# Start the local-attention input load before the last residual pair is stored, and interleave head 1's normalisation with head 0's score copies

A Trainium2 kernel in raw Bass, reviewed for correctness before it was run.

## The reference

~~~python
import numpy as np
import jax
import jax.numpy as jnp
def _softmax(x, axis=-1):
    return jax.nn.softmax(x, axis=axis)
def _gelu(x):
    return jax.nn.gelu(x, approximate=True)
def _silu(x):
    return jax.nn.silu(x)
def _sigmoid(x):
    return jax.nn.sigmoid(x)
def _layernorm(x, axis=-1, eps=1e-05):
    m = jnp.mean(x, axis=axis, keepdims=True)
    v = jnp.var(x, axis=axis, keepdims=True)
    return (x - m) / jnp.sqrt(v + eps)
def _scatter_add(tgt, idx, src, axis=0):
    return tgt.at[idx].add(src)
def _segment_sum(src, seg, n):
    return jax.ops.segment_sum(src, seg, n)
kernel_name = 'mk_conv_preact_d2_conv_nchw256_r4_98800e'
def setup_inputs(seed: int=0):
    np.random.seed(seed)
    _w = jnp.asarray
    def _rec_inputs():
        import jax
        import jax.numpy as jnp
        _gk = jax.random.key(seed)
        x = -8.268e-05 + 0.9999 * jax.random.normal(jax.random.fold_in(_gk, 1), (16, 64, 56, 56), jnp.float32)
        return x
    x = _rec_inputs()
    def _L0_conv_setup():
        import jax, jax.numpy as jnp
        import numpy as np
        B, C, H, W = (16, 64, 56, 56)
        HEADS, DH, WS = (16, 16, 7)
        EPS = 1e-06
        key = jax.random.key(seed)
        k1, k2, k3 = jax.random.split(key, 3)
        return {'x': jax.random.normal(k1, (B, C, H, W), jnp.float32), 'bn_gamma': jnp.ones((C,), jnp.float32), 'bn_beta': jnp.zeros((C,), jnp.float32), 'bn_mean': jnp.zeros((C,), jnp.float32), 'bn_var': jnp.ones((C,), jnp.float32), 'qk_w': jax.random.normal(k2, (2 * C, C), jnp.float32) * 0.02, 'v_w': jax.random.normal(k3, (C, C), jnp.float32) * 0.02}
    _L0_conv_all = _L0_conv_setup()
    _L0_conv_in = {k: v for k, v in _L0_conv_all.items() if k in ('bn_gamma', 'bn_beta', 'bn_mean', 'bn_var', 'qk_w', 'v_w')}
    del _L0_conv_all
    def _L1_conv_setup():
        import jax, jax.numpy as jnp
        import numpy as np
        KSIZE = 5
        PAD = 2
        DILATE = 1
        STRIDE = 1
        NHEADS = 8
        def extract_patches(x, ksize=KSIZE, pad=PAD, dilate=DILATE, stride=STRIDE):
            N, D, H, W = x.shape
            xp = jnp.pad(x, ((0, 0), (0, 0), (pad, pad), (pad, pad)))
            Ho = (H + 2 * pad - dilate * (ksize - 1) - 1) // stride + 1
            Wo = (W + 2 * pad - dilate * (ksize - 1) - 1) // stride + 1
            slices = []
            for i in range(ksize):
                for j in range(ksize):
                    r0, c0 = (i * dilate, j * dilate)
                    slices.append(xp[:, :, r0:r0 + (Ho - 1) * stride + 1:stride, c0:c0 + (Wo - 1) * stride + 1:stride])
            return jnp.stack(slices, axis=2)
        key = jax.random.key(seed)
        k1, k2 = jax.random.split(key)
        N, D, H, W = (8, 64, 56, 56)
        outC = 64
        x = jax.random.normal(k1, (N, D, H, W), dtype=jnp.float32)
        w_out = jax.random.normal(k2, (outC, D), dtype=jnp.float32) * (1.0 / np.sqrt(D))
        b_out = jnp.zeros((outC,), dtype=jnp.float32)
        return {'x': x, 'w_out': w_out, 'b_out': b_out}
    _L1_conv_all = _L1_conv_setup()
    _L1_conv_in = {k: v for k, v in _L1_conv_all.items() if k in ('w_out', 'b_out')}
    del _L1_conv_all
    return {'x': x, 'L0_conv_bn_gamma': _L0_conv_in['bn_gamma'], 'L0_conv_bn_beta': _L0_conv_in['bn_beta'], 'L0_conv_bn_mean': _L0_conv_in['bn_mean'], 'L0_conv_bn_var': _L0_conv_in['bn_var'], 'L0_conv_qk_w': _L0_conv_in['qk_w'], 'L0_conv_v_w': _L0_conv_in['v_w'], 'L1_conv_w_out': _L1_conv_in['w_out'], 'L1_conv_b_out': _L1_conv_in['b_out']}
def reference(x, L0_conv_bn_gamma, L0_conv_bn_beta, L0_conv_bn_mean, L0_conv_bn_var, L0_conv_qk_w, L0_conv_v_w, L1_conv_w_out, L1_conv_b_out):
    import jax
    import jax.numpy as jnp
    def _L0_conv_ref(x, bn_gamma, bn_beta, bn_mean, bn_var, qk_w, v_w):
        import jax, jax.numpy as jnp
        import numpy as np
        B, C, H, W = (16, 64, 56, 56)
        HEADS, DH, WS = (16, 16, 7)
        EPS = 1e-06
        Bb, Cc, Hh, Ww = x.shape
        scale = DH ** (-0.5)
        inv = bn_gamma / jnp.sqrt(bn_var + EPS)
        xn = (x - bn_mean[:, None, None]) * inv[:, None, None] + bn_beta[:, None, None]
        n1, n2 = (Hh // WS, Ww // WS)
        t = xn.reshape(Bb, Cc, WS, n1, WS, n2).transpose(0, 3, 5, 2, 4, 1)
        tok = t.reshape(Bb * n1 * n2, WS * WS, Cc)
        qk = (tok @ qk_w.T).reshape(-1, WS * WS, 2, HEADS, DH)
        q = qk[:, :, 0].transpose(0, 2, 1, 3)
        k = qk[:, :, 1].transpose(0, 2, 1, 3)
        attn = jax.nn.softmax(jnp.einsum('bhqd,bhkd->bhqk', q, k) * scale, axis=-1)
        v = jax.nn.relu(tok @ v_w.T).reshape(-1, WS * WS, HEADS, DH).transpose(0, 2, 1, 3)
        o = jnp.einsum('bhqk,bhkd->bhqd', attn, v)
        o = o.transpose(0, 2, 1, 3).reshape(Bb, n1, n2, WS, WS, Cc)
        out = o.transpose(0, 5, 3, 1, 4, 2).reshape(Bb, Cc, Hh, Ww)
        return out
    def _L1_conv_ref(x, w_out, b_out):
        import jax, jax.numpy as jnp
        import numpy as np
        KSIZE = 5
        PAD = 2
        DILATE = 1
        STRIDE = 1
        NHEADS = 8
        def extract_patches(x, ksize=KSIZE, pad=PAD, dilate=DILATE, stride=STRIDE):
            N, D, H, W = x.shape
            xp = jnp.pad(x, ((0, 0), (0, 0), (pad, pad), (pad, pad)))
            Ho = (H + 2 * pad - dilate * (ksize - 1) - 1) // stride + 1
            Wo = (W + 2 * pad - dilate * (ksize - 1) - 1) // stride + 1
            slices = []
            for i in range(ksize):
                for j in range(ksize):
                    r0, c0 = (i * dilate, j * dilate)
                    slices.append(xp[:, :, r0:r0 + (Ho - 1) * stride + 1:stride, c0:c0 + (Wo - 1) * stride + 1:stride])
            return jnp.stack(slices, axis=2)
        N, D, H, W = x.shape
        K2 = KSIZE * KSIZE
        hdim = D // NHEADS
        patches = extract_patches(x)
        p = patches.reshape(N, NHEADS, hdim, K2, H, W)
        q = x.reshape(N, NHEADS, hdim, 1, H, W)
        scores = (p * q).sum(axis=2, keepdims=True)
        att = jax.nn.softmax(scores, axis=3)
        out = (p * att).sum(axis=3).reshape(N, D, H, W)
        out = jnp.einsum('ndhw,od->nohw', out, w_out) + b_out[None, :, None, None]
        return out
    def _gn(v, G=32, eps=1e-05):
        B_, C_, H_, W_ = v.shape
        g = v.reshape(B_, G, C_ // G, H_, W_)
        m = jnp.mean(g, axis=(2, 3, 4), keepdims=True)
        s = jnp.var(g, axis=(2, 3, 4), keepdims=True)
        return ((g - m) / jnp.sqrt(s + eps)).reshape(v.shape)
    def _ln_c(v, eps=1e-06):
        m = jnp.mean(v, axis=1, keepdims=True)
        s = jnp.var(v, axis=1, keepdims=True)
        return (v - m) / jnp.sqrt(s + eps)
    def _ln_t(v, eps=1e-05):
        m = jnp.mean(v, axis=-1, keepdims=True)
        s = jnp.var(v, axis=-1, keepdims=True)
        return (v - m) / jnp.sqrt(s + eps)
    def _to_tokens(v):
        B_, C_, H_, W_ = v.shape
        return v.reshape(B_, C_, H_ * W_).transpose(0, 2, 1)
    def _from_tokens(t, like):
        B_, C_, H_, W_ = like.shape
        return t.transpose(0, 2, 1).reshape(B_, C_, H_, W_)
    x = x + _L0_conv_ref(_gn(x), L0_conv_bn_gamma, L0_conv_bn_beta, L0_conv_bn_mean, L0_conv_bn_var, L0_conv_qk_w, L0_conv_v_w)
    x = x + _L1_conv_ref(_gn(x), L1_conv_w_out, L1_conv_b_out)
    return x
_drawn_inputs = setup_inputs
def setup_inputs(seed=0):
    import zlib
    import numpy as np
    out = dict(_drawn_inputs(seed))
    spreads = {'L0_conv_bn_gamma': (1.0, 0.6),
     'L0_conv_bn_beta': (0.0, 0.8),
     'L0_conv_bn_mean': (0.0, 0.8),
     'L0_conv_bn_var': (1.0, 0.6),
     'L1_conv_b_out': (0.0, 0.1)}
    factors = {'L0_conv_qk_w': 8.0, 'L0_conv_v_w': 3.025}
    for name, (base, spread) in spreads.items():
        noise = np.random.default_rng([zlib.crc32(name.encode()), seed]).standard_normal(out[name].shape)
        drawn = base * np.exp(spread * noise) if base else spread * noise
        out[name] = jnp.asarray(drawn.astype(out[name].dtype))
    for name, factor in factors.items():
        out[name] = (out[name] * factor).astype(out[name].dtype)
    return out
~~~

## The kernel before

This version passed the check below.

Parts that the change does not touch are left out, as marked.

~~~python
from contextlib import ExitStack
import concourse.bass as bass
from concourse import mybir
F32 = mybir.dt.float32
ALU = mybir.AluOpType
ACT = mybir.ActivationFunctionType
AX_X = mybir.AxisListType.X
P = 128
B, C, H, W = 16, 64, 56, 56
HW = H * W
BP = B // 2
BANK = 512
WS = 7
NI = H // WS
S = WS * WS
SP = 64
ELT = 4 * S
UT = 2 * ELT
HEADS_R = 8
UNITS = BP * NI
VW = 48
ATT_SCALE = 16 ** -0.5
BN_EPS = 1e-6
GN_EPS = 1e-5
CHUNKS = 7
STATS_UNIT = 6
STATS_OF = [range(CHUNKS + (BP - 1) * CHUNKS * q // (4 * STATS_UNIT), CHUNKS + (BP - 1) * CHUNKS * (q + 1) // (4 * STATS_UNIT))
            for q in range(4 * STATS_UNIT)]
PEEL = STATS_UNIT + 1
PAIRS_OF_TURN = [slice(0, 1), slice(1, BP), slice(0, BP)]
KS = 5
R = 2
RG = 8
GR = H // RG
HR = GR + 2 * R
WP = W + 2 * R
HALO = HR * WP
RAW = HR * W
PIX = GR * W
LH = 8
HD = C // LH
NK = KS * KS
CH = HD // 2
TILE = CH * (GR + R) * (W + R)
HALF_PLANE = [(0, 0), (0, 1), (0, 2)] + [(dy, dx) for dy in (1, 2) for dx in range(-2, 3)]
ALL_SHIFTS = [(dy, dx) for dy in range(-2, 3) for dx in range(-2, 3)]
# ... lines 47 to 57 left out
SLOTS = {"dve": 2, "pool": 3}
S_TILES = len(HALF_PLANE)
MAX_PARTS, SUB_PARTS = 4, KS
SOFT_STEPS = 2 * MAX_PARTS + SUB_PARTS + 1
RATES = {"dve": (1.04, 130.0), "pool": (2.15, 150.0), "pe": (1.67, 0.0), "act": (0.85, 250.0)}
SOFT_SAME = 4
GROUP = 4
SOFT_RUN = 1
SCORES_TO = 130e3
LATE_PIXELS = 6e3
# ... lines 68 to 74 left out
def plan(scores, values, soft_first=SOFT_STEPS, soft_last=0, norm_first=False, group=GROUP, scores_to=SCORES_TO,
# ... lines 76 to 118 left out
    def vector_step(time, wait):
# ... lines 120 to 138 left out
        if sub:
            exps["end"] = act(free["dve"], span("act", KS * PIX), ("exp", (offset, m - MAX_PARTS)))
            exps["todo"] -= offset
        return True
    while s or v[0] or v[1]:
# ... lines 144 to 167 left out
        elif can_v:
            n = group if who == "dve" else 1
            task = ("v", half, tuple(v[half][:n]))
            v[half] = v[half][n:]
            columns = CH * PIX
            length = (2 * len(task[2]) - 1) * span(who, columns)
        else:
# ... lines 175 to 186 left out
ONLY_S = plan(True, False, soft_last=SOFT_SAME)
SECOND = plan(True, True, soft_first=SOFT_SAME, soft_last=SOFT_SAME, soft_run=2)
FULL = plan(True, True, soft_first=SOFT_SAME, soft_last=SOFT_SAME, norm_first=True)
LAST = plan(True, True, soft_first=SOFT_SAME, soft_last=SOFT_STEPS, norm_first=True, scores_to=67.5e3, group=2)
ONLY_V = plan(False, True, norm_first=True, group=3)
PLANS = [ONLY_S, SECOND] + [FULL] * (LH - 3) + [LAST, ONLY_V]
# ... lines 193 to 215 left out
def build(nc, x, bn_gamma, bn_beta, bn_mean, bn_var, qk_w, v_w, w_out, b_out, out):
    x1_flat = nc.dram_tensor("x1_dram", (1, 2 * C * BP * HW + 2 * R * W), F32).ap()
    x1_dram = x1_flat[0:1, R * W:R * W + 2 * C * BP * HW].rearrange("o (p bp n) -> p (o bp) n", p=2 * C, bp=BP)
    attn_dram = nc.dram_tensor("attn_dram", (2, C, BP, RG, PIX), F32).ap()
    x_rows = x.rearrange("(bp b2) c h w -> (b2 c) bp (h w)", b2=2)
    out_rows = out.rearrange("(bp b2) c h w -> (b2 c) bp (h w)", b2=2)
    attn_rows = attn_dram.rearrange("b2 c bp rg n -> (b2 c) bp (rg n)")
    with ExitStack() as ctx:
        def sem(name):
            return ctx.enter_context(nc.semaphore(name))
        consts = ctx.enter_context(nc.sbuf_tensor("consts", [P, 2400], F32))
        arena = ctx.enter_context(nc.sbuf_tensor("arena", [P, 50400], F32))
        PS = ctx.enter_context(nc.psum_tensor("PS", [P, 8, BANK], F32))
# ... lines 229 to 245 left out
        bn_inv, bn_off = const(1), const(1)
        chunk_stats = const(UNITS * 6)
        mean_var = const(BP * 2).rearrange("p (b s) -> p b s", s=2)
        g_mean, g_dev, g_std = const(BP), const(BP), const(BP)
# ... lines 250 to 257 left out
        t_scale, t_bias, t_tmp = const(BP), const(BP), const(BP)
        xs = room(BP * HW).rearrange("p (b n) -> p b n", b=BP)
        tok = [room(UT) for _ in range(2)]
        qk_sb = [[room(UT + SP) for _ in range(2)] for _ in range(2)]
# ... lines 262 to 270 left out
        used[1] = 0
        raw = room(CH * RAW)
        smax, lsum = room(PIX), room(PIX)
        lden = [room(PIX)]
        xh, sc = [], []
        for _ in range(2):
            xh.append(room(HD * HALO).rearrange("p (c h w) -> p c h w", c=HD, h=HR))
            sc.append(room(NK * PIX).rearrange("p (k n) -> p k n", k=NK))
            if len(sc) == 1:
                room(-used[1] % HW % 128)
                early_pairs = used[1] // HW
        raw_first = [raw] + [sc[1].rearrange("p k n -> p (k n)")[:, n * CH * RAW:(n + 1) * CH * RAW] for n in range(3)]
        dve_ring = [room(TILE) for _ in range(SLOTS["dve"])]
        dve_extra = [room(CH * PIX) for _ in range(2)]
        pool_ring = [room(TILE) for _ in range(SLOTS["pool"])]
        lden.append(room(PIX))
        o_loc = room(CH * PIX).rearrange("p (c n) -> p c n", c=CH)
        used[1] = 0
        x1_in = [room(HW) for _ in range(BP)]
        at_in = [room(HW) for _ in range(BP)]
        x_loaded = [sem(f"x_loaded{i}") for i in range(BP)]
        par_loaded = sem("par_loaded")
# ... lines 293 to 318 left out
        ot_done = sem("ot_done")
        x1_stats = sem("x1_stats")
        res_ready = sem("res_ready")
        added = sem("added")
# ... lines 323 to 325 left out
        no_rows_ready = sem("no_rows_ready")
        edges_stored = sem("edges_stored")
        pads_zeroed = sem("pads_zeroed")
        x1_stored = sem("x1_stored")
        raw_first_loaded = [sem(f"raw_first_loaded{n}") for n in range(4)]
        raw_loaded = [sem("raw_loaded0"), sem("raw_loaded1")]
        scaled = sem("scaled")
# ... lines 333 to 352 left out
        def unit_pixels(u):
            off = (u // NI) * HW + (u % NI) * W
            first = arena[:, off:off + 1] if isinstance(u, int) else arena[:, bass.ds(off, 1)]
            return bass.AP(first.tensor, first.offset, [list(first.ap[0]), [1, NI], [NI * W, WS], [NI, WS]])
        def of_pair(t, u):
            return t[:, u // NI:u // NI + 1] if isinstance(u, int) else t[:, bass.ds(u // NI, 1)]
        def residue(buf, e, r):
            return buf[:, e * ELT + r:e * ELT + r + 4 * (SP - 1) + 1:4]
        def units(eng, unit, peel=1):
            for u in range(peel):
                unit(u, u % 2, u == 0, False)
            with eng.Fori(0, (UNITS - 1 - peel) // 2) as i:
                unit(peel + 2 * i, peel % 2, False, False)
                unit(peel + 1 + 2 * i, 1 - peel % 2, False, False)
            for u in range(peel + (UNITS - 1 - peel) // 2 * 2, UNITS):
                unit(u, u % 2, False, u == UNITS - 1)
        def heads(eng, iteration, looped=LH - 4):
            iteration(0, 0, True, False, PLANS[0])
# ... lines 371 to 377 left out
        def multiply(eng, task, jp, buf):
            if task[0] == "s":
# ... lines 380 to 382 left out
                X = xh[jp][:, a * CH:(a + 1) * CH]
                tile = buf[:, 0:CH * rows * cols].rearrange("p (c h w) -> p c h w", c=CH, h=rows)
                return [(tile, X[:, :, r0:r0 + rows, c0:c0 + cols],
                         X[:, :, r0 + dy:r0 + dy + rows, c0 + dx:c0 + dx + cols])]
            _, half, ks = task
            X = xh[1 - jp][:, half * CH:(half + 1) * CH]
            ops = []
            for m, k in enumerate(ks):
                dst = dve_extra[m % 2] if m else buf[:, 0:CH * PIX]
                dy, dx = ALL_SHIFTS[k]
                weight = sc[1 - jp][:, k, :].rearrange("p (h w) -> p h w", w=W)
                ops.append((dst.rearrange("p (c h w) -> p c h w", c=CH, h=GR),
                            X[:, :, R + dy:R + dy + GR, R + dx:R + dx + W],
                            weight.unsqueeze(1).to_broadcast([P, CH, GR, W])))
            return ops
        def last_tile(steps, match, producers):
            return max(n for n, (who, t) in enumerate(steps) if who in producers and match(t))
        def await_sums(eng, j, steps, match):
            last = last_tile(steps, match, ("dve", "pool"))
            who = steps[last][0]
            eng.wait_ge(dprod_used if who == "dve" else pprod_used,
                        tiles_before(j, who) + count(steps[:last + 1], who))
        def await_products(eng, j, steps, half):
            for who, made in (("dve", dprod), ("pool", pprod)):
                last = last_tile(steps, lambda t: t[:2] == ("v", half), (who,))
                eng.wait_ge(made, tiles_before(j, who) + count(steps[:last + 1], who))
        def await_operands(eng, j, task, seen):
            if task[0] == "s" and task[2] not in seen:
                seen.add(task[2])
                eng.wait_ge(xh_ready, 2 * j + task[2] + 1)
            if task[0] == "v" and "v" not in seen:
                seen.add("v")
                eng.wait_ge(lexp_done, SUB_PARTS * j)
        @block.sync
        def _(sp):
            sp.dma_start(xs[:, 0, :], x_rows[:, 0, :]).then_inc(x_loaded[0], 16)
            sp.wait_ge(w_zeroed, 1)
            for b2 in range(2):
                rows = slice(b2 * C, (b2 + 1) * C)
                sp.dma_start(w_nat[b2][:, rows], qk_w).then_inc(par_loaded, 16)
                sp.dma_start(w_nat[2][rows, rows], v_w).then_inc(par_loaded, 16)
                sp.dma_start(w_nat[3][rows, rows], w_out).then_inc(par_loaded, 16)
                for n, v in enumerate((bn_gamma, bn_beta, bn_mean, bn_var, b_out)):
                    sp.dma_start(par[rows, n:n + 1], v.rearrange("(c o) -> c o", o=1)).then_inc(par_loaded, 16)
            for bp in range(1, BP):
                sp.dma_start(xs[:, bp, :], x_rows[:, bp, :]).then_inc(x_loaded[bp], 16)
            sp.wait_ge(no_rows_ready, 1)
            sp.dma_start(x1_flat[0:1, 0:R * W], no_rows[0:1, :]).then_inc(edges_stored, 16)
            sp.dma_start(x1_flat[0:1, R * W + 2 * C * BP * HW:], no_rows[0:1, :]).then_inc(edges_stored, 16)
            for bp in range(BP):
                sp.wait_ge(added, NI * (bp + 1))
                sp.dma_start(x1_dram[:, bp, :], xs[:, bp, :]).then_inc(x1_stored, 16)
            sp.wait_ge(x1_stored, 16 * BP)
            sp.wait_ge(edges_stored, 32)
            def load_half(j, a):
                early = isinstance(j, int) and j < 2
                buf = (raw_first[2 * j + a] if early else raw).rearrange("p (c n) -> p c n", c=CH)
                loaded = raw_first_loaded[2 * j + a] if early else raw_loaded[a]
                for b2 in range(2):
                    off = b2 * C * BP * HW + (j * HD + a * CH) * BP * HW
                    at = x1_flat[0:1, off:off + 1] if isinstance(j, int) else x1_flat[0:1, bass.ds(off, 1)]
                    src = bass.AP(at.tensor, at.offset, [[PIX, C], [BP * HW, CH], [1, RAW]])
                    sp.dma_start(buf[b2 * C:(b2 + 1) * C], src).then_inc(loaded, 16)
            def store_half(j, a):
                for b2 in range(2):
                    c0 = j * HD + a * CH
                    dst = attn_dram[b2, c0:c0 + CH] if isinstance(j, int) else attn_dram[b2, bass.ds(c0, CH)]
                    sp.dma_start(dst.rearrange("c bp rg n -> (bp rg) c n"),
                                 o_loc[b2 * C:(b2 + 1) * C]).then_inc(o_stored, 16)
            for j in range(2):
                for a in range(2):
                    if (j, a) == (0, 1):
                        sp.wait_ge(x1_stats, UNITS)
                    load_half(j, a)
            def reload_x1(bp):
                sp.dma_start(x1_in[bp], x1_dram[:, bp, :]).then_inc(x1_reloaded[bp], 16)
            def iteration(j, jp, do_s, do_v, steps):
                if isinstance(j, int) and j == LH:
                    sp.wait_ge(dprod, tiles_before(LH, "dve"))
                    sp.wait_ge(pprod, tiles_before(LH, "pool"))
                    sp.wait_ge(out_norm, 2 * (LH - 1))
                    sp.wait_ge(lden_done, LH)
                    for bp in range(early_pairs):
                        reload_x1(bp)
                for a in range(2):
                    if do_s and do_v and not (isinstance(j, int) and j + 1 >= LH):
                        sp.wait_ge(xh_ready, 2 * (j + 1) + a)
                        load_half(j + 1, a)
                    if do_v:
                        sp.wait_ge(out_norm, 2 * (j - 1) + a + 1)
                        store_half(j - 1, a)
            heads(sp, iteration)
            sp.wait_ge(o_stored, 16 * 4 * LH)
            for bp in range(BP):
                if bp >= early_pairs:
                    reload_x1(bp)
                sp.dma_start(at_in[bp], attn_rows[:, bp, :]).then_inc(attn_loaded[bp], 16)
            for bp in range(BP):
                sp.wait_ge(fin_ready, 2 * bp + 2)
                sp.dma_start(out_rows[:, bp, :], x1_in[bp]).then_inc(out_stored, 16)
            sp.wait_ge(out_stored, 16 * BP)
        @block.gpsimd
        def _(pool):
            for w in w_nat:
                i = nc.gpsimd.memset(w, 0.0)
            i.then_inc(w_zeroed, 1)
            nc.gpsimd.memset(ident, 0.0)
            nc.gpsimd.memset(pair_mean, 0.5)
            nc.gpsimd.memset(row_sel, 1.0)
            nc.gpsimd.memset(edge_ones, 1.0)
            nc.gpsimd.memset(no_rows, 0.0).then_inc(no_rows_ready, 1)
            nc.gpsimd.memset(head_mask, 1.0).then_inc(masks_ready, 1)
            pool.wait_ge(masks_ready, 1)
            nc.gpsimd.affine_select(out=ident, in_=ident, compare_op=ALU.not_equal, fill=1.0, base=0,
                                    pattern=[[-1, P]], channel_multiplier=1)
            groups = pair_mean.rearrange("p (j k) -> p j k", k=2)
            nc.gpsimd.affine_select(out=groups, in_=groups, compare_op=ALU.is_ge, fill=0.0, base=0,
                                    pattern=[[-2, C], [0, 2]], channel_multiplier=1)
            for n in range(2):
                nc.gpsimd.affine_select(out=row_sel[:, n * C:(n + 1) * C], in_=row_sel[:, n * C:(n + 1) * C],
                                        compare_op=ALU.is_ge, fill=0.0, base=RG * BP * n, pattern=[[1, C]],
                                        channel_multiplier=-RG)
                nc.gpsimd.affine_select(out=edge_ones[:, n * 16:(n + 1) * 16], in_=edge_ones[:, n * 16:(n + 1) * 16],
                                        compare_op=ALU.not_equal, fill=0.0, base=-(RG - 1) * n,
                                        pattern=[[-RG, 16]], channel_multiplier=1)
            slots = head_mask.rearrange("p (j h) -> p j h", h=2)
            nc.gpsimd.affine_select(out=slots, in_=slots, compare_op=ALU.is_ge, fill=0.0, base=0,
                                    pattern=[[-16, 4], [-64, 2]], channel_multiplier=1).then_inc(masks_ready, 1)
            pool.wait_ge(masks_ready, 2)
            for n in range(2):
                nc.gpsimd.affine_select(out=row_sel[:, n * C:(n + 1) * C], in_=row_sel[:, n * C:(n + 1) * C],
                                        compare_op=ALU.is_ge, fill=0.0, base=RG - 1 - RG * BP * n, pattern=[[-1, C]],
                                        channel_multiplier=RG)
            nc.gpsimd.affine_select(out=groups, in_=groups, compare_op=ALU.is_ge, fill=0.0, base=1,
                                    pattern=[[2, C], [0, 2]], channel_multiplier=-1)
# ... lines 518 to 541 left out
            def add_residual(u, up):
                pool.wait_ge(res_ready, 2 * u + 2)
                v = unit_pixels(u)
                nc.gpsimd.tensor_tensor(v, v, res[up].rearrange("p (i a c) -> p i a c", i=NI, a=WS),
                                        ALU.add).then_inc(added, 1)
            def unit(u, up, first, last):
# ... lines 548 to 555 left out
            units(pool, unit, peel=2)
            add_residual(UNITS - 2, 0)
            add_residual(UNITS - 1, 1)
            pool.wait_ge(x1_stored, 16 * BP)
            pool.wait_ge(x1_stats, UNITS)
            for q in xh:
                nc.gpsimd.memset(q[:, :, :, 0:R], 0.0)
# ... lines 563 to 579 left out
        def _(act):
# ... lines 581 to 590 left out
            def gather(u, up):
                nc.scalar.activation(tok[up].rearrange("p (i a c) -> p i a c", i=NI, a=WS), unit_pixels(u),
                                     ACT.Identity, bias=of_pair(t_bias, u), scale=of_pair(t_scale, u)
                                     ).then_inc(tok_ready, 1)
# ... lines 595 to 609 left out
                act.wait_ge(sub_done, n + 1)
                nc.scalar.activation(probs[k][:, :, 0:S], probs[k][:, :, 0:S], ACT.Exp,
                                     scale=ATT_SCALE).then_inc(exp_done, 1)
            def copy_transposed(n, k, ready=True):
                act.wait_ge(pt_done, n + 1)
                if not (isinstance(n, int) and n < 2):
                    act.wait_ge(pv_done, n - 1)
                nc.scalar.activation(probs_T[k % 2].rearrange("p j n -> p (j n)"), PS[:, 4 + k % 2, :],
                                     ACT.Copy).then_inc(pt_copied, 1)
            gather(0, 0)
            for b2 in range(2):
                copy_qk(0, 0, b2)
            copy_v(0, 0)
            def unit(u, up, first, last):
                for k in range(4):
                    n = 4 * u + k
                    if not (first and k == 0):
                        copy_transposed(n - 1, (k - 1) % 4)
                    exponentials(n, k)
                    if k < 2:
                        place_values(u, up, k)
                    if not last:
                        if k == 0:
                            gather(u + 1, 1 - up)
                        elif k < 3:
                            copy_qk(u + 1, 1 - up, k - 1)
                        else:
                            copy_v(u + 1, 1 - up)
                if isinstance(u, int) and u == STATS_UNIT:
                    group_roots(1)
                    nc.scalar.preload_act_table(ACT.Exp)
                    act.wait_ge(affine_ready, 2)
            units(act, unit, peel=PEEL)
            copy_transposed(4 * UNITS - 1, 3)
            group_roots(2)
            nc.scalar.preload_act_table(ACT.Exp)
            act.wait_ge(row_par_ready, 1)
            def param(n, c):
                return row_par[:, n * C + c:n * C + c + 1] if isinstance(c, int) else \
                    row_par[:, bass.ds(n * C + c, 1)]
            def normalise_half(j, jp, a):
                if isinstance(j, int) and j < 2:
                    act.wait_ge(raw_first_loaded[2 * j + a], 32)
                else:
                    act.wait_ge(raw_loaded[a], 32 * (j - 1))
                buf = (raw_first[2 * j + a] if isinstance(j, int) and j < 2 else raw).rearrange("p (c n) -> p c n", c=CH)
                for c in range(CH):
                    chan = j * HD + a * CH + c
                    i = nc.scalar.activation(xh[jp][:, a * CH + c, :, R:R + W],
                                             buf[:, c, :].rearrange("p (h w) -> p h w", w=W),
                                             ACT.Identity, bias=param(1, chan), scale=param(0, chan))
                i.then_inc(scaled, 1)
                act.wait_ge(scaled, 2 * j + a + 1)
                for n, h in enumerate((0, R + GR)):
                    rows = xh[jp][:, a * CH:(a + 1) * CH, h:h + R, R:R + W]
                    i = nc.scalar.activation(rows, rows, ACT.Copy, scale=edge[:, n:n + 1])
                i.then_inc(xh_ready, 1)
            def copy_scores(j, jp, t, steps):
                await_sums(act, j, steps, lambda task: task[:2] == ("s", t))
                dy, dx = HALF_PLANE[t]
                r0, rows, c0, cols = region(dy, dx)
                segs = segments(rows, cols)
                for sy, sx, py, px in {(dy, dx, 0, 0), (-dy, -dx, -dy, -dx)}:
                    top, left = R + py - r0, R + px - c0
                    dst = sc[jp][:, slot_of(sy, sx), :].rearrange("p (h w) -> p h w", w=W)
                    for s, (a, b) in enumerate(segs):
                        lo, hi = max(a, top), min(b, top + GR)
                        if lo >= hi:
                            continue
                        src = PS[:, 2 * (t % 2) + s, 0:(b - a) * cols].rearrange("p (h w) -> p h w", w=cols)
                        i = nc.scalar.activation(dst[:, lo - top:hi - top], src[:, lo - a:hi - a, left:left + W],
                                                 ACT.Copy)
                i.then_inc(sc_copied, 1)
            def iteration(j, jp, do_s, do_v, steps):
                if not do_s:
                    return
                if isinstance(j, int) and j == 0:
                    for head in range(2):
                        for a in range(2):
                            normalise_half(head, head, a)
                else:
                    act.wait_ge(dprod, tiles_before(j, "dve"))
                    act.wait_ge(pprod, tiles_before(j, "pool"))
                for kind, task in steps:
                    if kind == "copy":
                        copy_scores(j, jp, task, steps)
                    elif kind == "exp":
                        offset, m = task
                        act.wait_ge(lsub_done, SUB_PARTS * (j - offset) + m + 1)
                        v = sc[(jp + offset) % 2][:, m * KS:(m + 1) * KS, :].rearrange("p k n -> p (k n)")
                        nc.scalar.activation(v, v, ACT.Exp).then_inc(lexp_done, 1)
                    elif kind == "pixels" and not (isinstance(j, int) and j + 1 >= LH):
                        await_products(act, j, steps, task)
                        normalise_half(j + 1, 1 - jp, task)
            heads(act, iteration)
        @block.vector
        def _(dve):
            steps = [0]
            def step(i):
                steps[0] += 1
                i.then_inc(st, 1)
                dve.wait_ge(st, steps[0])
            def group_stats(stage, turn, chunks):
                b0, b1 = PAIRS_OF_TURN[turn].start, PAIRS_OF_TURN[turn].stop
                mean, var = mean_var[:, b0:b1, 0], mean_var[:, b0:b1, 1]
                g_m, g_d, g_s, tmp = (t[:, b0:b1] for t in (g_mean, g_dev, g_std, t_tmp))
                paired = PS[:, 1, b0:b1]
                if stage == 0:
                    for bp in range(b0, b1):
                        i = nc.vector.bn_aggr(mean_var[:, bp, :], chunk_stats[:, bp * chunks * 6:(bp + 1) * chunks * 6])
                    step(i)
                    nc.vector.tensor_copy(tmp, mean).then_inc(gn_in, 1)
                elif stage == 1:
                    dve.wait_ge(gn_out, 2 * turn + 1)
                    step(nc.vector.tensor_copy(g_m, paired))
                    step(nc.vector.tensor_tensor(g_d, mean, g_m, ALU.subtract))
                    step(nc.vector.tensor_tensor(g_s, g_d, g_d, ALU.mult))
                    nc.vector.tensor_tensor(tmp, g_s, var, ALU.add).then_inc(gn_in, 1)
                elif stage == 2:
                    dve.wait_ge(gn_out, 2 * turn + 2)
                    nc.vector.tensor_scalar(g_s, paired, GN_EPS, None, ALU.add).then_inc(sq_in, 1)
                else:
                    dve.wait_ge(sq_out, turn + 2)
                    step(nc.vector.reciprocal(g_rstd[:, b0:b1], g_d))
                    return nc.vector.scalar_tensor_tensor(out=g_bias[:, b0:b1], in0=g_m, scalar=-1.0,
                                                          in1=g_rstd[:, b0:b1], op0=ALU.mult, op1=ALU.mult)
            def stats(chunks):
                for n in chunks:
                    if n % CHUNKS == 0:
                        dve.wait_ge(x_loaded[n // CHUNKS], 16)
                    w = HW // CHUNKS
                    i = nc.vector.bn_stats(chunk_stats[:, 6 * n:6 * n + 6],
                                           xs[:, n // CHUNKS, n % CHUNKS * w:(n % CHUNKS + 1) * w])
# ... lines 743 to 789 left out
            def order_tokens(u, up):
# ... lines 791 to 793 left out
                for e in range(2):
                    src = PS[:, 7, e * 2 * P:(e + 1) * 2 * P].rearrange("p (h r s) -> p h r s", h=2, r=2)[:, :, :, 0:S]
                    dst = res[up][:, e * ELT:(e + 1) * ELT].rearrange("p (s r h) -> p h r s", r=2, h=2)
                    nc.vector.tensor_copy(dst, src).then_inc(res_ready, 1)
            def unit(u, up, first, last):
                for k in range(4):
# ... lines 800 to 813 left out
            def unit_stats(u):
                s = chunk_stats[:, 6 * u:6 * u + 6] if isinstance(u, int) else chunk_stats[:, bass.ds(6 * u, 6)]
                nc.vector.bn_stats(s, unit_pixels(u)).then_inc(x1_stats, 1)
            units(dve, unit, peel=PEEL)
            normalise(4 * UNITS - 2, 2, 1)
            normalise(4 * UNITS - 1, 3, 1)
            order_tokens(UNITS - 1, 1)
            for u in range(UNITS - 3, UNITS):
                dve.wait_ge(added, u + 1)
                unit_stats(u)
            dve.wait_ge(x1_stats, UNITS)
            for stage in range(4):
                i = group_stats(stage, 2, NI)
            i.then_inc(pair_ready, 1)
            dve.wait_ge(sel_done, 1)
# ... lines 829 to 832 left out
            def norm_half(j, jp, a):
                if not (isinstance(j, int) and j == 0 and a == 0):
                    dve.wait_ge(o_stored, 64 * j + 32 * a)
                nc.vector.tensor_tensor(o_loc, PS[:, 4:8, 0:PIX],
                                        lden[jp].unsqueeze(1).to_broadcast([P, CH, PIX]),
                                        ALU.mult).then_inc(out_norm, 1)
            def softmax_step(j, jp, m):
                w = PIX // MAX_PARTS
                if m < MAX_PARTS:
                    if m == 0:
# ... lines 843 to 848 left out
                if m < SUB_PARTS:
                    if m == 0:
                        dve.wait_ge(lmax_done, MAX_PARTS * (j + 1))
                    v = sc[jp][:, m * KS:(m + 1) * KS, :]
                    nc.vector.tensor_tensor(v, v, smax.unsqueeze(1).to_broadcast([P, KS, PIX]),
                                            ALU.subtract).then_inc(lsub_done, 1)
                    return
# ... lines 856 to 865 left out
            def iteration(j, jp, do_s, do_v, steps):
# ... lines 867 to 869 left out
                for who, task in steps:
                    if who == "norm":
                        offset, half = task
                        dve.wait_ge(lden_done, j - offset + 1)
                        if offset == 1:
                            await_sums(dve, j, steps, lambda t: t[:2] == ("v", half))
                        else:
                            dve.wait_ge(dprod_used, tiles_before(j, "dve"))
                            dve.wait_ge(pprod_used, tiles_before(j, "pool"))
                        norm_half(j - offset, (jp + offset) % 2, half)
                    if who == "soft":
                        offset, m = task
                        softmax_step(j - offset, (jp + offset) % 2, m)
                    if who != "dve":
                        continue
                    await_operands(dve, j, task, seen)
                    if not (isinstance(j, int) and j == 0 and n < SLOTS["dve"]):
                        dve.wait_ge(dprod_used, slot_free(j, n, "dve"))
                    buf = dve_ring[n % SLOTS["dve"]]
                    ops = multiply(dve, task, jp, buf)
                    if task[0] == "s":
                        _, rows, _, cols = region(*HALF_PLANE[task[1]])
# ... lines 892 to 894 left out
                        dve.wait_ge(dlink, linked)
                        nc.vector.tensor_tensor(buf[:, 0:w], buf[:, 0:w], buf[:, w:2 * w], ALU.add).then_inc(dprod, 1)
                    elif len(ops) == 1:
                        nc.vector.tensor_tensor(*ops[0], ALU.mult).then_inc(dprod, 1)
                    else:
                        total = buf[:, 0:CH * PIX]
                        nc.vector.tensor_tensor(*ops[0], ALU.mult).then_inc(dlink, 1)
                        dve.wait_ge(dprod, done + n)
# ... lines 903 to 921 left out
            for bp in range(BP):
                dve.wait_ge(x1_reloaded[bp], 16)
                for g in range(2):
                    dve.wait_ge(fproj, 2 * bp + g + 1)
                    x1_part = x1_in[bp][:, g * 4 * PIX:(g + 1) * 4 * PIX].rearrange("p (k n) -> p k n", k=4)
                    nc.vector.scalar_tensor_tensor(out=x1_part, in0=PS[:, 4 * g:4 * g + 4, 0:PIX],
                                                   scalar=par[:, 4:5], in1=x1_part,
                                                   op0=ALU.add, op1=ALU.add).then_inc(fin_ready, 1)
        @block.tensor
        def _(pe):
            pe.wait_ge(masks_ready, 3)
            pe.wait_ge(par_loaded, 16 * 16)
            for n, w in enumerate(w_nat):
                i = nc.tensor.transpose(PS[:, 1, n * P:(n + 1) * P], w, ident)
            i.then_inc(w_transposed, 1)
            def pair_means(turn, k):
                pe.wait_ge(gn_in, 2 * turn + k + 1)
                nc.tensor.matmul(PS[:, 1, 0:BP], pair_mean, t_tmp, start=True, stop=True).then_inc(gn_out, 1)
            pe.wait_ge(wT_ready, 2)
            for k in range(2):
                pair_means(0, k)
            def project_qk(u, up, b2):
                if b2 == 0:
                    pe.wait_ge(tok_ready, u + 1)
                if not (isinstance(u, int) and u == 0 and b2 == 0):
                    pe.wait_ge(proj_copied, 3 * u + b2)
                nc.tensor.matmul(PS[:, 0, 0:UT], wqk_T[b2], tok[up], start=True, stop=True).then_inc(proj_done, 1)
            def project_v(u, up):
                pe.wait_ge(proj_copied, 3 * u + 2)
                nc.tensor.matmul(PS[:, 0, 0:UT], wv_T, tok[up], start=True, stop=True).then_inc(proj_done, 1)
            def transpose_v(u, up):
                pe.wait_ge(proj_copied, 3 * u + 3)
                if not (isinstance(u, int) and u == 0):
                    pe.wait_ge(vbd_ready, 2 * u)
                for e in range(2):
                    for r in range(2):
                        i = nc.tensor.transpose(PS[:, 1, (2 * e + r) * P:(2 * e + r + 1) * P],
                                                v_ch[up][:, e, 2 * r:2 * r + 2, :].rearrange("p r s -> p (r s)"), ident)
                i.then_inc(vtr_done, 1)
            def scores(n, k, up):
# ... lines 962 to 965 left out
                for r in range(2):
                    dst = PS[r * SP:(r + 1) * SP, 2 + k % 2, :].rearrange("p (h s) -> p h s", s=SP)[:, :, 0:S]
                    i = nc.tensor.matmul(dst, residue(qk_sb[up][b2], e, r), k_bd[k][:, r], start=True, stop=True)
                i.then_inc(s_done, 1)
            def transpose_probs(n, k):
# ... lines 971 to 973 left out
                for j in range(4):
                    i = nc.tensor.transpose(PS[:, 4 + k % 2, j * P:(j + 1) * P],
                                            probs[k][:, 2 * j:2 * j + 2, :].rearrange("p h s -> p (h s)"), ident)
                i.then_inc(pt_done, 1)
            def weigh_values(n, k, up, vbd):
# ... lines 979 to 983 left out
                for j in range(4):
                    g = b2 * 4 + j
                    i = nc.tensor.matmul(PS[:, 6, 2 * VW * j:2 * VW * (j + 1)], probs_T[k % 2][:, j, :],
                                         v_bd[up][e][:, g:g + 9:8, :], start=True, stop=True)
                i.then_inc(pv_done, 1)
# ... lines 989 to 1031 left out
            pe.wait_ge(pair_ready, 1)
            nc.tensor.transpose(PS[0:2 * BP, 1, 0:P], g_pair, ident).then_inc(sel_done, 1)
            pe.wait_ge(pair_ready, 2)
            for n in range(2):
# ... lines 1036 to 1084 left out
_INS = ["x", "L0_conv_bn_gamma", "L0_conv_bn_beta", "L0_conv_bn_mean", "L0_conv_bn_var", "L0_conv_qk_w",
        "L0_conv_v_w", "L1_conv_w_out", "L1_conv_b_out"]
def kernel(**inputs):
# ... lines 1088 to 1093 left out
    for name in _INS:
        a = _np.ascontiguousarray(inputs[name])
        arrays[f"in_{name}_dram"] = a
        args.append(nc.dram_tensor(f"in_{name}_dram", a.shape, _mybir.dt.from_np(a.dtype), kind="ExternalInput").ap())
    args.append(nc.dram_tensor("out_dram", (B, C, H, W), _mybir.dt.float32, kind="ExternalOutput").ap())
# ... lines 1099 to 1102 left out
~~~

## The change

The change shortens the hand-over from the window-attention stage to the local-attention stage. The load of head 0's first half is split: the row groups whose data come from the first seven image pairs are fetched once those pairs are in DRAM, and the remaining groups follow after the eighth pair is stored. On the activation engine, only head 0 is normalised up front. Head 1's two halves are normalised after the score copies of tiles 4 and 8, so the first scores can begin sooner.

~~~diff
--- before.py
+++ after.py
@@ -428,33 +428,40 @@
                 sp.dma_start(xs[:, bp, :], x_rows[:, bp, :]).then_inc(x_loaded[bp], 16)
             sp.wait_ge(no_rows_ready, 1)
             sp.dma_start(x1_flat[0:1, 0:R * W], no_rows[0:1, :]).then_inc(edges_stored, 16)
             sp.dma_start(x1_flat[0:1, R * W + 2 * C * BP * HW:], no_rows[0:1, :]).then_inc(edges_stored, 16)
-            for bp in range(BP):
+            def store_x1(bp):
                 sp.wait_ge(added, NI * (bp + 1))
                 sp.dma_start(x1_dram[:, bp, :], xs[:, bp, :]).then_inc(x1_stored, 16)
-            sp.wait_ge(x1_stored, 16 * BP)
-            sp.wait_ge(edges_stored, 32)
-            def load_half(j, a):
+            def load_half(j, a, g0=0, g1=C):
                 early = isinstance(j, int) and j < 2
                 buf = (raw_first[2 * j + a] if early else raw).rearrange("p (c n) -> p c n", c=CH)
                 loaded = raw_first_loaded[2 * j + a] if early else raw_loaded[a]
                 for b2 in range(2):
-                    off = b2 * C * BP * HW + (j * HD + a * CH) * BP * HW
+                    off = (b2 * C + j * HD + a * CH) * BP * HW + g0 * PIX
                     at = x1_flat[0:1, off:off + 1] if isinstance(j, int) else x1_flat[0:1, bass.ds(off, 1)]
-                    src = bass.AP(at.tensor, at.offset, [[PIX, C], [BP * HW, CH], [1, RAW]])
-                    sp.dma_start(buf[b2 * C:(b2 + 1) * C], src).then_inc(loaded, 16)
+                    src = bass.AP(at.tensor, at.offset, [[PIX, g1 - g0], [BP * HW, CH], [1, RAW]])
+                    sp.dma_start(buf[b2 * C + g0:b2 * C + g1], src).then_inc(loaded, 16)
             def store_half(j, a):
                 for b2 in range(2):
                     c0 = j * HD + a * CH
                     dst = attn_dram[b2, c0:c0 + CH] if isinstance(j, int) else attn_dram[b2, bass.ds(c0, CH)]
                     sp.dma_start(dst.rearrange("c bp rg n -> (bp rg) c n"),
                                  o_loc[b2 * C:(b2 + 1) * C]).then_inc(o_stored, 16)
-            for j in range(2):
-                for a in range(2):
-                    if (j, a) == (0, 1):
-                        sp.wait_ge(x1_stats, UNITS)
-                    load_half(j, a)
+            for bp in range(BP - 1):
+                store_x1(bp)
+            sp.wait_ge(edges_stored, 32)
+            sp.wait_ge(x1_stored, 16 * (BP - 1))
+            sp.wait_ge(x1_stats, NI)
+            split = (BP - 1) * RG - 1
+            load_half(0, 0, 0, split)
+            store_x1(BP - 1)
+            sp.wait_ge(x1_stored, 16 * BP)
+            load_half(0, 0, split, C)
+            sp.wait_ge(x1_stats, UNITS)
+            load_half(0, 1)
+            for a in range(2):
+                load_half(1, a)
             def reload_x1(bp):
                 sp.dma_start(x1_in[bp], x1_dram[:, bp, :]).then_inc(x1_reloaded[bp], 16)
             def iteration(j, jp, do_s, do_v, steps):
                 if isinstance(j, int) and j == LH:
@@ -648,9 +655,9 @@
                 return row_par[:, n * C + c:n * C + c + 1] if isinstance(c, int) else \
                     row_par[:, bass.ds(n * C + c, 1)]
             def normalise_half(j, jp, a):
                 if isinstance(j, int) and j < 2:
-                    act.wait_ge(raw_first_loaded[2 * j + a], 32)
+                    act.wait_ge(raw_first_loaded[2 * j + a], 64 if (j, a) == (0, 0) else 32)
                 else:
                     act.wait_ge(raw_loaded[a], 32 * (j - 1))
                 buf = (raw_first[2 * j + a] if isinstance(j, int) and j < 2 else raw).rearrange("p (c n) -> p c n", c=CH)
                 for c in range(CH):
@@ -683,17 +690,18 @@
             def iteration(j, jp, do_s, do_v, steps):
                 if not do_s:
                     return
                 if isinstance(j, int) and j == 0:
-                    for head in range(2):
-                        for a in range(2):
-                            normalise_half(head, head, a)
+                    for a in range(2):
+                        normalise_half(0, 0, a)
                 else:
                     act.wait_ge(dprod, tiles_before(j, "dve"))
                     act.wait_ge(pprod, tiles_before(j, "pool"))
                 for kind, task in steps:
                     if kind == "copy":
                         copy_scores(j, jp, task, steps)
+                        if isinstance(j, int) and j == 0 and task in (4, 8):
+                            normalise_half(1, 1, task // 8)
                     elif kind == "exp":
                         offset, m = task
                         act.wait_ge(lsub_done, SUB_PARTS * (j - offset) + m + 1)
                         v = sc[(jp + offset) % 2][:, m * KS:(m + 1) * KS, :].rearrange("p k n -> p (k n)")
~~~

## The check

The check is the build for the chip, then a run in the instruction-level simulator with its race detector on. The run must end, and the outputs must be finite and agree with the reference within bounds. The ways it can end:

A. it passes
B. a data race: two accesses to the same memory (SBUF, PSUM or DRAM) that nothing orders, a PSUM bank conflict among them
C. a semaphore race: a wait that different increments can meet, or an increment or clear that is not ordered with a wait and can change what the wait sees
D. deadlock or hang: instructions wait on each other for ever, whether the build finds the cycle, the simulator stops, or the run times out
E. NaN or inf turns up in an output or on the way
F. wrong values: finite, but they differ from the reference by more than the check allows
G. a read of memory that was never written or still holds another tile's data, or an access out of bounds
H. the build refuses the kernel: no space, an operand or instruction that the hardware rules do not allow, or a check of the builder such as low-precision accumulation
I. the chip stops the program with an error

## The review, before the run

**DRAM `x1_flat`, the early load against the last store (least trusted).** `load_half(0, 0, 0, split)` is issued after `sp.wait_ge(x1_stored, 16 * (BP - 1))`, so pairs 0 to 6 are in DRAM and pair 7 is not. Every byte this load reads must therefore lie outside pair 7.

The layout is `(p bp n)`, so each channel is a block of 8 * 3136 = 25088 floats, with pair 7 at 21952 to 25087. The `R * W` = 112 prefix shifts the view. Group g of a channel therefore reads block positions 392g - 112 up to, but not including, 392g + 504.

- Upper end: `split = (BP - 1) * RG - 1` = 55. Group 54 ends at 21672, below 21952. Group 55 would end at 22064, inside pair 7, and it is correctly deferred.
- Lower end: group 0 starts at -112. For `b2` = 0, channel 0 that is the zeroed prefix, covered by `edges_stored`. For channels 1 to 3 it is the last two rows of the previous channel's pair 7. For `b2` = 1, channel 0 it is channel 63 of the other half, also pair 7. So 7 of the 8 group-0 runs read 112 floats each that `store_x1(BP - 1)` has yet to write.

Nothing orders this load and that store. `store_x1` waits only for `added`, never for `raw_first_loaded[0]`. Issuing the two DMAs in order from one queue is no substitute: the Trainium skill, "DMA: Bandwidth & Descriptors", says ordering comes from the completion semaphore. The detector should see an unordered read and write of the same DRAM bytes. The old code issued every load after `x1_stored` reached 128.

The values are bad too. At read time these bytes have never been written, so the simulator supplies NaN. The second load covers groups 55 to 63 only, so group 0 is never refreshed. `normalise_half` masks the halo by multiplying with `edge[:, n:n + 1]`, and NaN times 0 stays NaN. ACT reaches this only after all units, `row_par_ready` and the full 64 on `raw_first_loaded[0]`, and that 64 needs the second load, which is issued after the pair-7 store. The race should therefore surface first, unless the simulator objects to the DMA's own NaN read.

**SBUF `raw` over `xs[:, 0]`.** `raw` takes 4 * 616 = 2464 floats at arena offset 0, inside pair 0's 3136. The pair-0 store is complete at 112, because exactly seven stores were issued. The pair-0 residual adds precede that store, the gathers precede the adds, and the statistics of units 0 to 7 are covered by `sp.wait_ge(x1_stats, NI)`. Safe.

**The other early buffers.** The loads into slices of `sc[1]` still follow `x1_stats` = `UNITS` and `x1_stored` = 128. `sc[1]` is next written by head 1's score copies, on ACT after `normalise_half(1, 1, 1)`. Safe.

**Counts.** `raw_first_loaded[0]` gets four DMAs of 16, matching the new 64. The others get two, matching 32. `x1_stored` waits use the full totals of 112 and 128. Safe.

**ACT reorder.** `HALF_PLANE` has 13 tiles, so copies 4 and 8 both occur, and `task // 8` gives halves 0 and 1. `scaled` and `xh_ready` still rise 1, 2, 3, 4 in order. Head 0 multiplies from `xh[0]` only. SP's wait for `xh_ready` = 4 before loading head 2 is still met.

**Deadlock.** SP's new waits depend on added units, statistics and stores, none of which need the early load. Head 1's normalisation waits only on loads issued without head 0's results. No cycle found.

**Shapes and build.** The destinations are partitions 0–54, 55–63, 64–118 and 119–127. Source and destination dimensions match: (55 or 9, 4, 616). The early calls use integer offsets. No new operand form appears.

**Numerics.** Apart from the halo, the arithmetic is unchanged.

Chances: A 4%, B 59%, C 2%, D 2%, E 18%, F 2%, G 11%, H 1%, I 1%.

Forecast: B

## The result

The version produced NaN or inf.

~~~text
NonfiniteError: x1_dram has 336 nan elements, 0.24793388429752067%
~~~

## The repair

A later version passed the same check. Against the failing version:

~~~diff
--- before.py
+++ after.py
@@ -447,21 +447,22 @@
                     dst = attn_dram[b2, c0:c0 + CH] if isinstance(j, int) else attn_dram[b2, bass.ds(c0, CH)]
                     sp.dma_start(dst.rearrange("c bp rg n -> (bp rg) c n"),
                                  o_loc[b2 * C:(b2 + 1) * C]).then_inc(o_stored, 16)
             for bp in range(BP - 1):
                 store_x1(bp)
             sp.wait_ge(edges_stored, 32)
             sp.wait_ge(x1_stored, 16 * (BP - 1))
             sp.wait_ge(x1_stats, NI)
             split = (BP - 1) * RG - 1
-            load_half(0, 0, 0, split)
+            load_half(0, 0, 1, split)
             store_x1(BP - 1)
             sp.wait_ge(x1_stored, 16 * BP)
+            load_half(0, 0, 0, 1)
             load_half(0, 0, split, C)
             sp.wait_ge(x1_stats, UNITS)
             load_half(0, 1)
             for a in range(2):
                 load_half(1, a)
             def reload_x1(bp):
                 sp.dma_start(x1_in[bp], x1_dram[:, bp, :]).then_inc(x1_reloaded[bp], 16)
             def iteration(j, jp, do_s, do_v, steps):
                 if isinstance(j, int) and j == LH:
@@ -650,19 +651,19 @@
             copy_transposed(4 * UNITS - 1, 3)
             group_roots(2)
             nc.scalar.preload_act_table(ACT.Exp)
             act.wait_ge(row_par_ready, 1)
             def param(n, c):
                 return row_par[:, n * C + c:n * C + c + 1] if isinstance(c, int) else \
                     row_par[:, bass.ds(n * C + c, 1)]
             def normalise_half(j, jp, a):
                 if isinstance(j, int) and j < 2:
-                    act.wait_ge(raw_first_loaded[2 * j + a], 64 if (j, a) == (0, 0) else 32)
+                    act.wait_ge(raw_first_loaded[2 * j + a], 96 if (j, a) == (0, 0) else 32)
                 else:
                     act.wait_ge(raw_loaded[a], 32 * (j - 1))
                 buf = (raw_first[2 * j + a] if isinstance(j, int) and j < 2 else raw).rearrange("p (c n) -> p c n", c=CH)
                 for c in range(CH):
                     chan = j * HD + a * CH + c
                     i = nc.scalar.activation(xh[jp][:, a * CH + c, :, R:R + W],
                                              buf[:, c, :].rearrange("p (h w) -> p h w", w=W),
                                              ACT.Identity, bias=param(1, chan), scale=param(0, chan))
                 i.then_inc(scaled, 1)
~~~

## Which parts matter

Each of these was run through the same check:

- only the part of the repair at lines 456 to 459 (from `load_half(0, 0, 0, split)`) of the failing version: failed with a semaphore race ("SemaphoreRace: Activation (I-1706) waits for semaphore $146 raw_first_loaded0 >= 64, which can be met by SP (I-97) (incremented it to 16), SP (I-98) (incremented it to 32), SP (I-102) (incremented it to 48), SP (I-103) (incremented it to 64) and also by SP (I-102) (incremented it to 48), SP (I-103) (incremented it to 64), SP (I-104) (incremented it to 80), SP (I-105) (incremented it to 96): on hardware the wait may pass after either.")
- only the part of the repair at lines 659 to 659 (from `act.wait_ge(raw_first_loaded[2 * j + a], 64 if (j, a) == (0, 0) else 3`) of the failing version: produced NaN or inf, as before

## Why

**The fault.** The line `load_half(0, 0, 0, split)` reads DRAM that the last pair's store has not yet written. In SP's program order it follows `sp.wait_ge(x1_stored, 16 * (BP - 1))`, so pairs 0 to 6 are stored. `store_x1(BP - 1)` comes only after it.

Each channel is a block of 8 * 3136 = 25088 floats, with pair 7 at 21952 to 25087. The source offset counts from the start of `x1_flat`, which has a prefix of `R * W` = 112 floats before the first block. Group g of a channel therefore reads block positions 392g - 112 up to, but not including, 392g + 504.

The choice `split` = 55 guards the upper end: group 54 stops at 21672. The lower end is unguarded. Group 0 starts 112 floats before its block, which is the last two rows of the previous channel's pair 7.

**The message.** One DMA of this load moves 55 * 4 * 616 = 135520 floats, and 336 / 135520 is 0.24793 %, the printed share. The count singles out the DMA with `b2` = 0. Its channel 0 reads the prefix, which is zeroed and covered by `edges_stored`. Channels 1 to 3 each read 112 unwritten floats, and 3 * 112 = 336. The DMA with `b2` = 1 would read 4 * 112 = 448, since its channel 0 follows channel 63.

The simulator fills unwritten memory with NaN. It reported the source tensor, `x1_dram`, so the run stopped at this read.

**The repair.** `load_half(0, 0, 1, split)` drops group 0 from the early load. Group 1 starts at 280, inside its own block and in pair 0. `load_half(0, 0, 0, 1)` fetches group 0 after `sp.wait_ge(x1_stored, 16 * BP)`, when all eight pairs are stored. This cures the fault: no early read touches pair 7, and the late read is ordered by the completion semaphore.

The change from 64 to 96 has nothing to do with the NaN. It follows from the extra call: three calls of two DMAs, 6 * 16 = 96. The runs of parts confirm both statements. The load lines alone removed the NaN but failed with a semaphore race, because a wait for 64 could pass with two of the six DMAs still unfinished. The wait alone left the NaN as before. Both are needed to pass.

**Not settled.** The early read and `store_x1(BP - 1)` also touch the same DRAM bytes with no semaphore between them. Whether the race detector would have reported that pair, had the run gone on, is not run. The ACT reordering and the `raw` overlay were left alone by the repair, and the repaired version passed with them.

## On a chip

The read is equally premature on a chip, and the Trainium skill, "DMA: Bandwidth & Descriptors", says that issue order on one queue does not order two DMAs, so those rows could hold old or new DRAM contents. From the code, they are the top halo of group 0, an image's first row group, which `ACT.Copy, scale=edge[:, n:n + 1]` appears meant to zero (the lines that fill `edge` are left out). Leftovers that stay finite through the scale and bias would then do no harm, while a NaN or inf would survive multiplication by zero; nothing shown says what such DRAM holds on a chip.

## The review in hindsight

The review named the cause exactly: the lower end of group 0, seven of eight runs of 112 floats in pair 7, and a store issued later. It then chose B at 59% and gave E 18%.

The step that went wrong is "The race should therefore surface first, unless the simulator objects to the DMA's own NaN read." It took ACT to be the first place where NaN would be noticed and gave no reason for setting the exception aside, beyond the 18% left on E.

The order of SP's lines spoke for the exception. The load stands before `store_x1(BP - 1)`, and that store still waits for `added` to reach `NI * BP`. When the load runs, the second party to the race may not exist yet, while the unwritten bytes are already being read. A check made at the read itself comes before a conflict that is found only when the later write runs.

The semaphore counts held up: 64 was the right total for the failing version's four DMAs, and the part run that added two more DMAs without raising the wait failed.

## What to carry to other kernels

When a load with a halo is split so that part of it starts before the last store, work out both ends of every piece in flat addresses. The first row group of a channel can reach back into the end of the previous channel, which may be the part stored last. Rows that are masked later are still read, and multiplying by zero does not remove NaN. When a repair adds DMAs to a semaphore and the wait can then be met by different sets of them, raise the wait to the new full total: here 64 of 96 was a semaphore race.
